# A change to a kernel

A Trainium2 kernel in raw Bass. Each change is traced through the code before it is run; then its result is given, and at the end why.

## The inputs

The reference program's inputs, by name, type and shape:

~~~text
x: float32 [4, 256, 128]
ctx_1024: float32 [4, 256, 128]
_lenS2: int32 [4]
L0_attn_lower_bound: float32 [128]
L0_attn_attn_norm_w: float32 [128]
L0_attn_w_i: float32 [128, 128]
L0_attn_w_f: float32 [128, 128]
L0_attn_w_g: float32 [128, 128]
L0_attn_g_norm_w: float32 [128]
L0_attn_w_o: float32 [128, 128]
L0_attn_mlp_norm_w: float32 [128]
L0_attn_w_gate: float32 [704, 128]
L0_attn_w_down: float32 [128, 352]
L0_xattn_W: float32 [128, 128]
L0_xattn_b: float32 [128]
L0_ffn_W1: float32 [8, 128, 512]
L0_ffn_b1: float32 [8, 512]
L0_ffn_W2: float32 [8, 512, 128]
L0_ffn_b2: float32 [8, 128]
L0_ffn_Wr: float32 [128, 8]
L0_ffn_br: float32 [8]
~~~

## The kernel

This version passes the check below. Parts that the changes do not touch are left out, as marked.

~~~python
import concourse.bass as bass
from concourse import mybir
from contextlib import ExitStack
BATCH, SEQ, D = 4, 256, 128
P = 128
TILES = SEQ // P
INNER = 352
EXPERTS, HIDDEN = 8, 512
CHUNKS = HIDDEN // P
BITLINEAR = ("w_i", "w_f", "w_g", "w_o")
EPS = 1e-6
LN_EPS = 1e-5
CLIP = 1e-5
QMAX = 127.0
ROUND = 1.5 * 2.0 ** 23
SCALE = float(D) ** -0.5
NEG = -1e13
PAIR, PAIRS, HBANKS, YBANKS = 2, BATCH // 2, 2, 2
X_UP = 2.0 ** 11
W_TARGET = 2.0 ** 13
FC2_LAG, GELU_LAG, HIGH_LAG, LOW_LAG = 7, 1, 2, 3
STAGES = ("ctx", "in_u", "in_var", "in_q", "in_deq", "if", "sigmoids", "g", "scan", "gain", "o", "out_var", "out_q",
          "res", "mlp_var", "mlp_q", "gate0", "gate1", "zsq0", "gate2", "zsq1", "gate3", "zsq2", "zsq3", "z_var",
          "z_q0", "z_q1", "z_q2", "z_q3", "down", "x1", "scores", "softmax", "turn", "attend", "ln2", "x2", "x2_lo",
          "router", "weigh", "bias2")
def hi_on_act(k, e, c):
    return k == 1
def lo_on_pool(k, e, c):
    return k == 0 or c % 2 == 0
# ... lines 30 to 35 left out
PAIR_LAG = 12
def schedule():
    def experts(k, between=()):
        out, units, done = [], EXPERTS * CHUNKS, 0
        for u in range(units + FC2_LAG):
            for what, lag in (("fc1", 0), ("gelu", GELU_LAG), ("high", HIGH_LAG), ("low", LOW_LAG), ("fc2", FC2_LAG)):
                if 0 <= u - lag < units:
                    out.append((what, k, *divmod(u - lag, CHUNKS)))
            if u >= FC2_LAG and (u - FC2_LAG) % CHUNKS == CHUNKS - 1:
                out.append(("combine", k, (u - FC2_LAG) // CHUNKS))
            n = min(len(between), (u + 1) * len(between) // (units - 1))
            out += between[done:n]
            done = n
        return out + [("final", k)]
    rows = [[("ab", k, stage) for stage in STAGES] for k in range(PAIRS)]
    squares = [("wsquare", m, e) for e in range(EXPERTS) for m in range(2)] + [("wnorm",)]
    splits = [("wsplit", m, e) for e in range(EXPERTS) for m in range(2)]
    order = [("masks", 0)]
    for n, stage in enumerate(rows[0]):
        order.append(stage)
        if n == 3:
            order.append(("ternary", 0))
        if n == 9:
            order += [("ternary", 1), ("masks", 1)]
        if n >= PAIR_LAG:
            order.append(rows[1][n - PAIR_LAG])
        if n >= 8 and squares:
            order.append(squares.pop(0))
        if n >= 25 and splits:
            order.append(splits.pop(0))
    order += splits
    return order + experts(0, rows[1][len(rows[0]) - PAIR_LAG:]) + experts(1)
SCHEDULE = schedule()
class Steps:
    def __init__(self, sem):
        self.sem, self.count = sem, 0
    def mark(self, instruction):
        instruction.then_inc(self.sem, 1)
        self.count += 1
        return self.count
def decoder_layer(nc, x, ctx_mem, pads, lower_bound, attn_norm_w, w_i, w_f, w_g, g_norm_w, w_o,
                  mlp_norm_w, w_gate, w_down, xattn_w, xattn_b, w1, b1, w2, b2, wr, br, out):
    fp32, bf16, fp16, int32 = mybir.dt.float32, mybir.dt.bfloat16, mybir.dt.float16, mybir.dt.int32
    ALU, ACT, AX = mybir.AluOpType, mybir.ActivationFunctionType, mybir.AxisListType.X
    AXY = mybir.AxisListType.XY
    PT = PAIR * TILES
    GATE_ROWS = 2 * INNER
    GATE_BLOCKS = -(-GATE_ROWS // P)
    GATE_TAIL = GATE_ROWS - (GATE_BLOCKS - 1) * P
    DOWN = [(c, min(P, INNER - c * P)) for c in range(-(-INNER // P))]
    WCOLS = 4 * D + GATE_BLOCKS * D + INNER
    WEIGHT_COLS = [(k * D, (k + 1) * D) for k in range(4)] + [(4 * D, 4 * D + GATE_BLOCKS * D), (WCOLS - INNER, WCOLS)]
    stack = ExitStack()
    with stack:
        def sb(name, shape, dt=fp32):
            return stack.enter_context(nc.sbuf_tensor(name, shape, dt))
        def pb(name, shape, dt=fp32):
            return stack.enter_context(nc.psum_tensor(name, shape, dt))
        def sem(name):
            return stack.enter_context(nc.semaphore(name))
# ... lines 96 to 100 left out
        kpos = sb("kpos", [P, SEQ])
# ... lines 102 to 106 left out
        GATE_AT, DOWN_AT = 4 * D, 4 * D + GATE_BLOCKS * D
        attn_raw = wraw[:, 0:GATE_AT].rearrange("p (k d) -> p k d", k=4)
# ... lines 109 to 119 left out
        norm_w = sb("norm_w", [P, 3, D])
        gw_half = sb("gw_half", [P, D])
        xb_bias = sb("xb_bias", [P, D])
        br_bc = sb("br_bc", [P, EXPERTS])
# ... lines 124 to 126 left out
        xw_raw = sb("xw_raw", [P, D])
        xw_T = sb("xw_T", [P, D])
        wr_sb = sb("wr_sb", [P, EXPERTS])
        b2_sb = sb("b2_sb", [EXPERTS, D])
        b1_rows = sb("b1_rows", [EXPERTS * CHUNKS, P])
        b1_T = sb("b1_T", [P, EXPERTS * CHUNKS])
        w_sb = [sb(f"w{m}_sb", [P, EXPERTS, HIDDEN]) for m in (1, 2)]
# ... lines 134 to 144 left out
        ctx = sb("ctx", [P, PAIRS, PT, D])
        pad_i = sb("pad_i", [P, BATCH], int32)
        pad_f = sb("pad_f", [P, BATCH])
        def pairs(name, shape, dt=fp32):
            return [sb(f"{name}_{k}", shape, dt) for k in range(PAIRS)]
        qneg = pairs("qneg", [P, PT])
        negmask = pairs("negmask", [P, PT, SEQ])
        NORMS = ("in", "out", "mlp", "z")
# ... lines 153 to 230 left out
        A = [pb(f"A{s}", [P, 512]) for s in range(PAIRS)]
        B = [pb(f"B{s}", [P, 512]) for s in range(PAIRS)]
        H = [pb(f"H{k}", [P, PAIR * SEQ]) for k in range(HBANKS)]
        Y = [pb(f"Y{k}", [P, PT, D]) for k in range(YBANKS)]
        Y0 = Y[0][:].rearrange("p j d -> p (j d)")
        x_loaded, ctx_loaded = [sem(f"x_loaded{k}") for k in range(PAIRS)], [sem(f"ctx_loaded{k}") for k in range(PAIRS)]
        pad_loaded = sem("pad_loaded")
        wattn_loaded, wgate_loaded, wdown_loaded = sem("wattn_loaded"), sem("wgate_loaded"), sem("wdown_loaded")
        norm_loaded, lb_loaded, small_loaded = sem("norm_loaded"), sem("lb_loaded"), sem("small_loaded")
        w_loaded = [[sem(f"w{m}_loaded{e}") for e in range(EXPERTS)] for m in (1, 2)]
        stored = sem("stored")
        pad_zeroed, pool_step, ident_ready, ones_ready = (
            sem("pad_zeroed"), sem("pool_step"), sem("ident_ready"), sem("ones_ready"))
        wabs_ready, wtot_ready, wscale_ready = sem("wabs_ready"), sem("wtot_ready"), sem("wscale_ready")
        wmagic_ready, wclip_ready, wT_ready, wT_moved = (
            sem("wmagic_ready"), sem("wclip_ready"), sem("wT_ready"), sem("wT_moved"))
# ... lines 247 to 252 left out
        squares = {into: {t: sem(f"squares_{into}_{t}") for t in NORMS} for into in ("ssx", "ssu")}
# ... lines 254 to 269 left out
        mask_ready, scores_done, sc_ready, prob_ready = sem("mask_ready"), sem("scores_done"), sem("sc_ready"), sem("prob_ready")
# ... lines 271 to 287 left out
        def rows_of(dram, k):
            return dram[PAIR * k:PAIR * (k + 1)].rearrange("r (j p) d -> p (r j) d", p=P)
        def every_tile(row):
            return row.unsqueeze(1).to_broadcast([P, PT, row.shape[1]])
# ... lines 292 to 305 left out
        @block.sync
        def _(sp):
            sp.dma_start(xt[:, 0], rows_of(x, 0)).then_inc(x_loaded[0], 16)
            for k, w in enumerate((w_i, w_f, w_g, w_o)):
                sp.dma_start(attn_raw[:, k, :], w).then_inc(wattn_loaded, 16)
            sp.dma_start(lb[:], lower_bound.rearrange("(p a) -> p a", a=1)).then_inc(lb_loaded, 16)
            sp.dma_start(xt[:, 1], rows_of(x, 1)).then_inc(x_loaded[1], 16)
            sp.wait_ge(pad_zeroed, 1)
            sp.dma_start(gate_raw[:, 0:GATE_BLOCKS - 1, :],
                         w_gate[0:(GATE_BLOCKS - 1) * P, :].rearrange("(k p) d -> p k d", p=P)).then_inc(wgate_loaded, 16)
            sp.dma_start(gate_raw[0:GATE_TAIL, GATE_BLOCKS - 1, :],
                         w_gate[(GATE_BLOCKS - 1) * P:GATE_ROWS, :]).then_inc(wgate_loaded, 16)
            sp.dma_start(down_raw, w_down).then_inc(wdown_loaded, 16)
            for e in range(EXPERTS):
                sp.dma_start(w_sb[0][:, e, :], w1[e]).then_inc(w_loaded[0][e], 16)
                sp.dma_start(w_sb[1][:, e, :].rearrange("p (c d) -> p c d", c=CHUNKS),
                             w2[e].rearrange("(c p) d -> p c d", p=P)).then_inc(w_loaded[1][e], 16)
            for k in range(PAIRS):
                for r in range(PAIR):
                    sp.wait_ge(out_ready, PT * k + TILES * (r + 1))
                    sp.dma_start(tiles_of(out, PAIR * k + r), acc[:, k, r * TILES:(r + 1) * TILES, :]).then_inc(stored, 16)
            sp.wait_ge(stored, 16 * BATCH)
        @block.gpsimd
        def _(pool):
# ... lines 330 to 343 left out
            pool.wait_ge(pool_step, n)
            step.mark(v.tensor_copy(qpos[:], qpos_i[:]))
            step.mark(v.tensor_copy(kpos[:], kpos_i[:]))
            pool.wait_ge(pad_loaded, 16)
            n = step.mark(v.tensor_copy(pad_f[:], pad_i[:]))
            pool.wait_ge(pool_step, n)
            pool.wait_ge(norm_loaded, 48)
            step.mark(v.tensor_scalar(gw_half[:], norm_w[:, 1, :], 0.5, None, ALU.mult))
            def masks(k):
                for r in range(PAIR):
                    g = PAIR * k + r
                    n = step.mark(v.tensor_scalar(qneg[k][:, r * TILES:(r + 1) * TILES], qpos[:], pad_f[:, g:g + 1], NEG / SCALE,
                                                  ALU.is_ge, ALU.mult))
                    pool.wait_ge(pool_step, n)
                    for j in range(r * TILES, (r + 1) * TILES):
                        v.tensor_scalar(negmask[k][:, j, :], kpos[:], pad_f[:, g:g + 1], qneg[k][:, j:j + 1],
                                        ALU.is_ge, ALU.mult).then_inc(mask_ready, 1)
            def root(t, k):
                pool.wait_ge(var_ready[t], k + 1)
                v.tensor_tensor(stat[k][t]["root"][:], stat[k][t]["var"][:], half[:], ALU.pow).then_inc(root_ready[t], 1)
# ... lines 364 to 366 left out
            def ab(k, stage):
                if stage == "in_var":
                    root("in", k)
                elif stage == "gain":
                    pool.wait_ge(sg_ready, k + 1)
                    v.tensor_tensor(gain[k][:], sg2[k][:], every_tile(gw_half[:]), ALU.mult).then_inc(gain_ready, 1)
                elif stage == "out_var":
                    root("out", k)
                elif stage == "mlp_var":
                    root("mlp", k)
                    pool.wait_ge(res_ready, PT * (k + 1))
                    v.tensor_tensor(xres[k], res[k][:], xt[:, k], ALU.add).then_inc(xres_ready, 1)
                elif stage == "z_var":
                    root("z", k)
                elif stage == "down":
                    inverse_root(0, k)
                elif stage == "x1":
                    pool.wait_ge(x1_ready, PT * (k + 1))
                    v.tensor_tensor(x1b[k][:], x1[k][:], every_tile(xb_bias[:]), ALU.add).then_inc(x1b_ready, 1)
                elif stage == "ln2":
                    inverse_root(1, k)
            def weights_norm():
                pool.wait_ge(wtot_moved, 1)
                v.tensor_tensor(w_norm[:], w_total[:], half[:, 0:2], ALU.pow).then_inc(wnorm_ready, 1)
            def split_weights(m, e):
                if m == 1:
                    pool.wait_ge(wup_ready, 1)
                    scaled = w_scaled[e % 2]
                    if e >= 2:
                        pool.wait_ge(w_lo_ready[m], e - 1)
                    n = step.mark(v.tensor_scalar(scaled[:], w_sb[m][:, e, :], w_up[:, m:m + 1], None, ALU.mult))
                    pool.wait_ge(pool_step, n)
                    pool.wait_ge(w_hi_ready[m], e + 1)
                    v.tensor_tensor(w_lo[m][:, e, :], scaled[:], w_hi[m][:, e, :], ALU.subtract).then_inc(w_lo_ready[m], 1)
            def hidden_low(k, e, c):
                n = (k * EXPERTS + e) * CHUNKS + c
                if lo_on_pool(k, e, c):
                    hi_wait(pool, n)
                    if n >= 2 * CHUNKS:
                        pool.wait_ge(fc2_done, n // CHUNKS - 1)
                    v.tensor_tensor(h_lo[:, e % 2, c, :], hid[:, c, :], h_hi[:, e % 2, c, :],
                                    ALU.subtract).then_inc(h_lo_pool, 1)
            def final(k):
                pool.wait_ge(ln_var[2], k + 1)
                v.tensor_tensor(frstd[:], flnv[:], fexp[:], ALU.pow).then_inc(ln_rstd[2], 1)
            for what in SCHEDULE:
                if what[0] == "ab":
                    ab(*what[1:])
                elif what[0] == "masks":
                    masks(what[1])
                elif what[0] == "wnorm":
                    weights_norm()
                elif what[0] == "wsplit":
                    split_weights(*what[1:])
                elif what[0] == "low":
                    hidden_low(*what[1:])
                elif what[0] == "final":
                    final(what[1])
        @block.scalar
        def _(act):
            a = nc.scalar
            for k, w in enumerate((attn_norm_w, g_norm_w, mlp_norm_w)):
                act.dma_start(norm_w[:, k, :], w.partition_broadcast(P)).then_inc(norm_loaded, 16)
            act.dma_start(pad_i[:], pads.partition_broadcast(P)).then_inc(pad_loaded, 16)
            for k in range(PAIRS):
                act.dma_start(ctx[:, k], rows_of(ctx_mem, k)).then_inc(ctx_loaded[k], 16)
            act.dma_start(xb_bias[:], xattn_b.partition_broadcast(P)).then_inc(small_loaded, 16)
            act.dma_start(br_bc[:], br.partition_broadcast(P)).then_inc(small_loaded, 16)
            act.dma_start(xw_raw[:], xattn_w).then_inc(small_loaded, 16)
            act.dma_start(wr_sb[:], wr).then_inc(small_loaded, 16)
            act.dma_start(b2_sb[:], b2).then_inc(small_loaded, 16)
            act.dma_start(b1_rows[:], b1.rearrange("e (c p) -> (e c) p", p=P)).then_inc(small_loaded, 16)
            def ternary(part):
                act.wait_ge(wscale_ready, part + 1)
                for k in ((0, 1, 2, 3), (4, 5))[part]:
                    lo, hi = WEIGHT_COLS[k]
                    a.activation(wmagic[:, lo:hi], wraw[:, lo:hi], ACT.Identity, bias=round_up[:],
                                 scale=wscale[:, k:k + 1]).then_inc(wmagic_ready, 1)
            def weights_square(m, e):
                act.wait_ge(w_loaded[m][e], 16)
                a.activation(w_lo[m][:, e, :], w_sb[m][:, e, :], ACT.Square,
                             accum_out=w_sumsq[:, m, e:e + 1]).then_inc(wsq_ready, 1)
            def split_weights(m, e):
                act.wait_ge(wup_ready, 1)
                a.activation(w_hi[m][:, e, :], w_sb[m][:, e, :], ACT.Copy, scale=w_up[:, m:m + 1]).then_inc(w_hi_ready[m], 1)
            def square_sums(t, k, source, into):
                for j in range(PT):
                    a.activation(junk[k][:, ("ssx", "ssu").index(into), j, :], source[:, j, :], ACT.Square,
                                 accum_out=stat[k][t][into][:, j:j + 1]).then_inc(squares[into][t], 1)
# ... lines 456 to 458 left out
            def ab(k, stage):
# ... lines 460 to 538 left out
                elif stage == "router":
                    act.wait_ge(lgt_ready, k + 1)
                    a.activation(tg[k][:], lgt[k][:], ACT.Tanh, scale=0.5).then_inc(tg_ready, 1)
                elif stage == "bias2":
                    act.wait_ge(gwT_ready, k + 1)
                    a.activation(gate_wT[k][:], B[k][0:EXPERTS, :], ACT.Copy).then_inc(gwT_moved, 1)
            def hidden(k, e, c):
                n = (k * EXPERTS + e) * CHUNKS + c
                act.wait_ge(fc1_done, n + 1)
                if n >= CHUNKS:
                    lo_wait(act, n - CHUNKS)
                    hi_wait(act, n - CHUNKS)
                a.activation(hid[:, c, :], H[n % HBANKS][:], ACT.Gelu, scale=w_down_scale[:, 0:1],
                             bias=b1_T[:, e * CHUNKS + c:e * CHUNKS + c + 1]).then_inc(gelu_done, 1)
            def hidden_high(k, e, c):
                n = (k * EXPERTS + e) * CHUNKS + c
                if hi_on_act(k, e, c):
                    act.wait_ge(gelu_done, n + 1)
                    if n >= 2 * CHUNKS:
                        act.wait_ge(fc2_done, n // CHUNKS - 1)
                    a.activation(h_hi[:, e % 2, c, :], hid[:, c, :], ACT.Copy).then_inc(h_hi_act, 1)
            for what in SCHEDULE:
                if what[0] == "ab":
                    ab(*what[1:])
                elif what[0] == "ternary":
                    ternary(what[1])
                elif what[0] == "wsquare":
                    weights_square(*what[1:])
                elif what[0] == "wsplit":
                    split_weights(*what[1:])
                elif what[0] == "gelu":
                    hidden(*what[1:])
                elif what[0] == "high":
                    hidden_high(*what[1:])
        @block.vector
        def _(dve):
# ... lines 575 to 578 left out
            def ternary_means(part):
                if part == 0:
                    dve.wait_ge(wattn_loaded, 64)
                    v.tensor_reduce(wabs[:, 0:4], attn_raw, AX, ALU.add, apply_absolute_value=True).then_inc(wabs_ready, 1)
                    cols, size = (0, 4), D * D
                else:
                    dve.wait_ge(wgate_loaded, 32)
                    v.tensor_reduce(wabs[:, 4:5], gate_raw, AXY, ALU.add, apply_absolute_value=True).then_inc(wabs_ready, 1)
                    dve.wait_ge(wdown_loaded, 16)
                    v.tensor_reduce(wabs[:, 5:6], down_raw, AX, ALU.add, apply_absolute_value=True).then_inc(wabs_ready, 1)
                    cols, size, bank = (4, 6), D * INNER, Y[1]
                dve.wait_ge(wtot_ready, part + 1)
                if part == 0:
                    n = step.mark(v.tensor_scalar(wmean[:, 0:4], Y[1][:, 0, 0:4], 1.0 / size, CLIP, ALU.mult, ALU.max))
                else:
                    step.mark(v.tensor_scalar(wmean[:, 4:5], Y[1][:, 0, 4:5], 0.5 / size, CLIP, ALU.mult, ALU.max))
                    n = step.mark(v.tensor_scalar(wmean[:, 5:6], Y[1][:, 0, 5:6], 1.0 / size, CLIP, ALU.mult, ALU.max))
                dve.wait_ge(vec_step, n)
                v.reciprocal(wscale[:, cols[0]:cols[1]], wmean[:, cols[0]:cols[1]]).then_inc(wscale_ready, 1)
                if part == 0:
                    dve.wait_ge(lb_loaded, 16)
                    step.mark(v.tensor_scalar(half_mean[:], wmean[:, 0:2], 0.5, None, ALU.mult))
                    n = step.mark(v.tensor_scalar(f_gain[:], lb[:], -0.5, 0.5, ALU.mult, ALU.add))
                    dve.wait_ge(vec_step, n)
                    step.mark(v.tensor_scalar(f_base[:], lb[:], f_gain[:], None, ALU.add))
                    n = step.mark(v.tensor_scalar(omf_bias[:], half_mean[:, 0:1], f_gain[:], None, ALU.mult))
                    dve.wait_ge(vec_step, n)
                    v.tensor_scalar(omf_scale[:], omf_bias[:], -1.0, None, ALU.mult).then_inc(omf_set, 1)
            def ternary_clip(part):
                for k in ((0, 1, 2, 3), (4, 5))[part]:
                    lo, hi = WEIGHT_COLS[k]
                    dve.wait_ge(wmagic_ready, k + 1)
                    v.tensor_scalar(wmagic[:, lo:hi], wmagic[:, lo:hi], ROUND + 1.0, ROUND - 1.0,
                                    ALU.min, ALU.max).then_inc(wclip_ready, 1)
            def ternary_move(part):
                if part == 0:
                    dve.wait_ge(wT_ready, 1)
                    v.tensor_scalar(attn_T[:], H[0][:], -ROUND, None, ALU.add).then_inc(wT_moved, 1)
                    return
                dve.wait_ge(wT_ready, 2)
                v.tensor_scalar(gate_T[:, 0:512], H[1][:], -ROUND, None, ALU.add).then_inc(wT_moved, 1)
                dve.wait_ge(wT_ready, 3)
                v.tensor_scalar(gate_T[:, 512:GATE_ROWS], Y0[:, 0:GATE_ROWS - 512], -ROUND, None, ALU.add).then_inc(wT_moved, 1)
                dve.wait_ge(wT_ready, 4)
                for c, rows in DOWN:
                    last = v.tensor_scalar(down_T[0:rows, c, :], H[0][0:rows, c * D:(c + 1) * D], -ROUND, None, ALU.add)
                last.then_inc(wT_moved, 1)
                dve.wait_ge(wT_ready, 5)
                v.tensor_copy(xw_T[:], H[1][:, 0:D])
                v.tensor_copy(b1_T[:], H[1][:, D:D + EXPERTS * CHUNKS]).then_inc(wT_moved, 1)
            def weights_power():
                dve.wait_ge(wsq_ready, 2 * EXPERTS)
                v.tensor_reduce(w_sum[:], w_sumsq[:], AX, ALU.add).then_inc(wsum_ready, 1)
                dve.wait_ge(wsum_done, 1)
                v.tensor_copy(w_total[:], Y[1][:, 0, 0:2]).then_inc(wtot_moved, 1)
            def weights_scale():
                dve.wait_ge(wnorm_ready, 1)
                n = step.mark(v.tensor_scalar(w_norm[:], w_norm[:], 1e-30, None, ALU.max))
                dve.wait_ge(vec_step, n)
                n = step.mark(v.tensor_scalar(w_power[:].bitcast(int32), w_norm[:].bitcast(int32), 0x7F800000, None,
                                              ALU.bitwise_and))
                dve.wait_ge(vec_step, n)
                n = step.mark(v.reciprocal(w_up[:], w_power[:]))
                step.mark(v.tensor_scalar(w_down_scale[:, 0:1], w_power[:, 0:1], 1.0 / (W_TARGET * X_UP), None, ALU.mult))
                step.mark(v.tensor_scalar(w_down_scale[:, 1:2], w_power[:, 1:2], 1.0 / W_TARGET, None, ALU.mult))
                dve.wait_ge(vec_step, n)
                v.tensor_scalar(w_up[:], w_up[:], W_TARGET, None, ALU.mult).then_inc(wup_ready, 1)
            def split_weights(m, e):
                if m == 0:
                    dve.wait_ge(wup_ready, 1)
                    dve.wait_ge(w_hi_ready[m], e + 1)
                    v.scalar_tensor_tensor(w_lo[m][:, e, :], w_sb[m][:, e, :], w_up[:, m:m + 1], w_hi[m][:, e, :],
                                           ALU.mult, ALU.subtract).then_inc(w_lo_ready[m], 1)
            def peak(t, k, source):
                made["peak", t, k] = step.mark(v.tensor_reduce(stat[k][t]["peak"][:], source, AX, ALU.max,
                                                               apply_absolute_value=True))
# ... lines 655 to 680 left out
                    n = step.mark(v.scalar_tensor_tensor(s["step"][:], s["root"][:], CLIP / QMAX, s["peakq"][:], ALU.mult, ALU.max))
# ... lines 682 to 696 left out
                return v.scalar_tensor_tensor(into[:], s["step"][:], scalar, s["rroot"][:], ALU.mult, ALU.mult)
# ... lines 698 to 711 left out
            def ab(k, stage):
                if stage == "in_u":
                    dve.wait_ge(x_loaded[k], 16)
                    dve.wait_ge(norm_loaded, 48)
                    v.tensor_tensor(u[k][:], xt[:, k], every_tile(norm_w[:, 0, :]), ALU.mult).then_inc(u_ready["in"], 1)
                    dve.wait_ge(u_ready["in"], k + 1)
                    peak("in", k, u[k][:])
# ... lines 719 to 762 left out
                elif stage == "res":
# ... lines 764 to 766 left out
                        v.scalar_tensor_tensor(res[k][:, j, :], A[k][:, j * D:(j + 1) * D], deq_o[k][:, j:j + 1],
                                               xt[:, k, j, :], ALU.mult, ALU.add).then_inc(res_ready, 1)
                    dve.wait_ge(res_ready, PT * (k + 1))
                    v.tensor_tensor(u[k][:], res[k][:], every_tile(norm_w[:, 2, :]), ALU.mult).then_inc(u_ready["mlp"], 1)
                    dve.wait_ge(u_ready["mlp"], k + 1)
                    peak("mlp", k, u[k][:])
                elif stage == "mlp_var":
# ... lines 774 to 878 left out
            def hidden_low(k, e, c):
                n = (k * EXPERTS + e) * CHUNKS + c
                if not lo_on_pool(k, e, c):
                    hi_wait(dve, n)
                    if n >= 2 * CHUNKS:
                        dve.wait_ge(fc2_done, n // CHUNKS - 1)
                    v.tensor_tensor(h_lo[:, e % 2, c, :], hid[:, c, :], h_hi[:, e % 2, c, :],
                                    ALU.subtract).then_inc(h_lo_vec, 1)
            def combine(k, e):
                n = k * EXPERTS + e
                if e == 0:
                    dve.wait_ge(acc_started, k + 1)
                    dve.wait_ge(gates_ready, k + 1)
                dve.wait_ge(fc2_done, n + 1)
                for j in range(PT):
                    if e:
                        dve.wait_ge(combined, PT * (n - 1) + j + 1)
                    v.scalar_tensor_tensor(acc[:, k, j, :], Y[n % YBANKS][:, j, :], gate_s[:, k, j, e:e + 1], acc[:, k, j, :],
                                           ALU.mult, ALU.add).then_inc(combined, 1)
            def final(k):
                dve.wait_ge(combined, PT * EXPERTS * (k + 1))
                for j in range(PT):
                    n = step.mark(v.bn_stats(fbn[:, j, :], acc[:, k, j, :]))
                dve.wait_ge(vec_step, n)
                for j in range(PT):
                    n = step.mark(v.bn_aggr(fmv[:, j, :], fbn[:, j, :]))
                dve.wait_ge(vec_step, n)
                v.tensor_scalar(flnv[:], fmv[:, :, 1], LN_EPS, None, ALU.add).then_inc(ln_var[2], 1)
                dve.wait_ge(ln_rstd[2], k + 1)
                for j in range(PT):
                    v.tensor_scalar(acc[:, k, j, :], acc[:, k, j, :], fmv[:, j, 0:1], frstd[:, j:j + 1],
                                    ALU.subtract, ALU.mult).then_inc(out_ready, 1)
            for what in SCHEDULE:
                if what[0] == "ab":
                    ab(*what[1:])
                elif what[0] == "ternary":
                    ternary_means(what[1])
                    ternary_clip(what[1])
                    ternary_move(what[1])
                elif what[0] == "wnorm":
                    weights_power()
                    weights_scale()
                elif what[0] == "wsplit":
                    split_weights(*what[1:])
                elif what[0] == "high":
                    hidden_high(*what[1:])
                elif what[0] == "low":
                    hidden_low(*what[1:])
                elif what[0] == "combine":
                    combine(what[1], what[2])
                elif what[0] == "final":
                    final(what[1])
        @block.tensor
        def _(pe):
            t_ = nc.tensor
            pe.wait_ge(ident_ready, 1)
            pe.wait_ge(ones_ready, 1)
            def ternary(part):
                pe.wait_ge(wabs_ready, (1, 3)[part])
                cols = ((0, 4), (4, 6))[part]
                if part:
                    pe.wait_ge(wT_moved, 1)
                    pe.wait_ge(wscale_ready, 1)
                t_.matmul(Y[1][:, 0, cols[0]:cols[1]], ones[:], wabs[:, cols[0]:cols[1]], start=True, stop=True).then_inc(wtot_ready, 1)
                if part == 0:
                    for k in range(4):
                        pe.wait_ge(wclip_ready, k + 1)
                        last = t_.transpose(H[0][:, k * D:(k + 1) * D], wmagic[:, k * D:(k + 1) * D], ident[:])
                    last.then_inc(wT_ready, 1)
                    return
                pe.wait_ge(wclip_ready, 6)
                for k in range(4):
                    last = t_.transpose(H[1][:, k * P:(k + 1) * P], wmagic[:, GATE_AT + k * D:GATE_AT + (k + 1) * D], ident[:])
                last.then_inc(wT_ready, 1)
                t_.transpose(Y0[:, 0:P], wmagic[:, GATE_AT + 4 * D:GATE_AT + 5 * D], ident[:])
                t_.transpose(Y0[:, P:P + GATE_TAIL], wmagic[0:GATE_TAIL, GATE_AT + 5 * D:GATE_AT + 6 * D],
                             ident[0:GATE_TAIL, 0:GATE_TAIL]).then_inc(wT_ready, 1)
                for c, rows in DOWN:
                    last = t_.transpose(H[0][0:rows, c * D:(c + 1) * D], wmagic[:, DOWN_AT + c * P:DOWN_AT + c * P + rows], ident[:])
                last.then_inc(wT_ready, 1)
                pe.wait_ge(small_loaded, 16 * 6)
                pe.wait_ge(wT_moved, 2)
                t_.transpose(H[1][:, 0:D], xw_raw[:], ident[:])
                t_.transpose(H[1][:, D:D + EXPERTS * CHUNKS], b1_rows[:],
                             ident[0:EXPERTS * CHUNKS, 0:EXPERTS * CHUNKS]).then_inc(wT_ready, 1)
# ... lines 964 to 967 left out
            def ab(k, stage):
# ... lines 969 to 1083 left out
                        last = t_.matmul(A[k][:, j * EXPERTS:(j + 1) * EXPERTS], x2_T[k][:, j * P:(j + 1) * P], wr_sb[:],
                                         start=True, stop=True)
                    last.then_inc(logits_done, 1)
                elif stage == "bias2":
                    pe.wait_ge(gatew_ready, k + 1)
                    for j in range(PT):
                        last = t_.transpose(B[k][0:EXPERTS, j * P:(j + 1) * P], gate_w[k][:, j, :], ident[:])
                    last.then_inc(gwT_ready, 1)
                    pe.wait_ge(gwT_moved, k + 1)
                    for j in range(PT):
                        last = t_.matmul(A[k][:, j * D:(j + 1) * D], gate_wT[k][:, j * P:(j + 1) * P], b2_sb[:], start=True, stop=True)
                    last.then_inc(b2_done, 1)
            def weights_sum():
                pe.wait_ge(wsum_ready, 1)
                pe.wait_ge(wscale_ready, 2)
                t_.matmul(Y[1][:, 0, 0:2], ones[:], w_sum[:], start=True, stop=True).then_inc(wsum_done, 1)
# ... lines 1100 to 1133 left out
                                     stop=(c == CHUNKS - 1))
                if j == PT - 1:
                    last.then_inc(fc2_done, 1)
            for what in SCHEDULE:
                if what[0] == "ab":
                    ab(*what[1:])
                elif what[0] == "ternary":
                    ternary(what[1])
                elif what[0] == "wnorm":
                    weights_sum()
                elif what[0] == "fc1":
                    fc1(*what[1:])
                elif what[0] == "fc2":
                    fc2(*what[1:])
_NAMES = ["x", "ctx_1024", "_lenS2", "L0_attn_lower_bound", "L0_attn_attn_norm_w", "L0_attn_w_i", "L0_attn_w_f",
# ... lines 1149 to 1151 left out
def kernel(**inputs):
# ... lines 1153 to 1157 left out
    for name in _NAMES:
        a = np.ascontiguousarray(inputs[name])
        arrays[f"in_{name}"] = a
        args.append(nc.dram_tensor(f"in_{name}", a.shape, mybir.dt.from_np(a.dtype), kind="ExternalInput").ap())
    out = nc.dram_tensor("out", (BATCH, SEQ, D), mybir.dt.float32, kind="ExternalOutput")
# ... lines 1163 to 1166 left out
~~~

## The check

Each version is built for the chip and then run in the instruction-level simulator with its race detector on. The run must end, and the outputs must be finite and agree with the reference within bounds. A version can fail by a data race, a semaphore race, a deadlock, NaN or inf, wrong values, a read of memory that it has not written, or a refusal by the build. The simulator fills memory that was never written with NaN and refuses most reads of bytes that still belong to an earlier tile.

## Change 1, to the kernel above

~~~diff
--- before.py
+++ after.py
@@ -16,13 +16,16 @@
 SCALE = float(D) ** -0.5
 NEG = -1e13
 PAIR, PAIRS, HBANKS, YBANKS = 2, BATCH // 2, 2, 2
+WLOAD = 2
+PT = PAIR * TILES
+TERNARY = ((0, 1, 2, 3), (4, 5))
 X_UP = 2.0 ** 11
 W_TARGET = 2.0 ** 13
 FC2_LAG, GELU_LAG, HIGH_LAG, LOW_LAG = 7, 1, 2, 3
 STAGES = ("ctx", "in_u", "in_var", "in_q", "in_deq", "if", "sigmoids", "g", "scan", "gain", "o", "out_var", "out_q",
           "res", "mlp_var", "mlp_q", "gate0", "gate1", "zsq0", "gate2", "zsq1", "gate3", "zsq2", "zsq3", "z_var",
           "z_q0", "z_q1", "z_q2", "z_q3", "down", "x1", "scores", "softmax", "turn", "attend", "ln2", "x2", "x2_lo",
-          "router", "weigh", "bias2")
+          "router", "weigh", "turn_gates", "bias2")
 def hi_on_act(k, e, c):
     return k == 1
 def lo_on_pool(k, e, c):
@@ -48,24 +51,26 @@
             done = n
         return out + [("final", k)]
     rows = [[("ab", k, stage) for stage in STAGES] for k in range(PAIRS)]
-    squares = [("wsquare", m, e) for e in range(EXPERTS) for m in range(2)] + [("wnorm",)]
-    splits = [("wsplit", m, e) for e in range(EXPERTS) for m in range(2)]
-    order = [("masks", 0)]
+    squares = [("wsquare", m, e) for e in range(EXPERTS) for m in range(2)] + [("sum_w",), ("total_w",), ("root_w",), ("scale_w",)]
+    splits = [(w, m, e) for e in range(EXPERTS) for m in range(2) for w in ("whigh", "wlow")]
+    order = [("setup",)] + [("masks", 0, h) for h in range(PT)]
     for n, stage in enumerate(rows[0]):
         order.append(stage)
         if n == 3:
-            order.append(("ternary", 0))
+            order += [("means", 0), ("mean_w", 0), ("round", 0), ("turn_w", 0)]
         if n == 9:
-            order += [("ternary", 1), ("masks", 1)]
+            order += [("means", 1), ("mean_w", 1), ("round", 1), ("turn_w", 1)] + [("masks", 1, h) for h in range(PT)]
         if n >= PAIR_LAG:
             order.append(rows[1][n - PAIR_LAG])
         if n >= 8 and squares:
             order.append(squares.pop(0))
-        if n >= 25 and splits:
-            order.append(splits.pop(0))
+        elif n >= 25 and splits:
+            order += [splits.pop(0), splits.pop(0)]
     order += splits
     return order + experts(0, rows[1][len(rows[0]) - PAIR_LAG:]) + experts(1)
 SCHEDULE = schedule()
+def order_of(engine):
+    return SCHEDULE
 class Steps:
     def __init__(self, sem):
         self.sem, self.count = sem, 0
@@ -78,7 +83,6 @@
     fp32, bf16, fp16, int32 = mybir.dt.float32, mybir.dt.bfloat16, mybir.dt.float16, mybir.dt.int32
     ALU, ACT, AX = mybir.AluOpType, mybir.ActivationFunctionType, mybir.AxisListType.X
     AXY = mybir.AxisListType.XY
-    PT = PAIR * TILES
     GATE_ROWS = 2 * INNER
     GATE_BLOCKS = -(-GATE_ROWS // P)
     GATE_TAIL = GATE_ROWS - (GATE_BLOCKS - 1) * P
@@ -236,8 +240,9 @@
         x_loaded, ctx_loaded = [sem(f"x_loaded{k}") for k in range(PAIRS)], [sem(f"ctx_loaded{k}") for k in range(PAIRS)]
         pad_loaded = sem("pad_loaded")
         wattn_loaded, wgate_loaded, wdown_loaded = sem("wattn_loaded"), sem("wgate_loaded"), sem("wdown_loaded")
-        norm_loaded, lb_loaded, small_loaded = sem("norm_loaded"), sem("lb_loaded"), sem("small_loaded")
-        w_loaded = [[sem(f"w{m}_loaded{e}") for e in range(EXPERTS)] for m in (1, 2)]
+        lb_loaded, small_loaded = sem("lb_loaded"), sem("small_loaded")
+        norm_loaded = [sem(f"norm_loaded{n}") for n in range(3)]
+        w_loaded = [[sem(f"w{m}_loaded{n}") for n in range(EXPERTS // WLOAD)] for m in (1, 2)]
         stored = sem("stored")
         pad_zeroed, pool_step, ident_ready, ones_ready = (
             sem("pad_zeroed"), sem("pool_step"), sem("ident_ready"), sem("ones_ready"))
@@ -306,9 +311,11 @@
         @block.sync
         def _(sp):
             sp.dma_start(xt[:, 0], rows_of(x, 0)).then_inc(x_loaded[0], 16)
-            for k, w in enumerate((w_i, w_f, w_g, w_o)):
-                sp.dma_start(attn_raw[:, k, :], w).then_inc(wattn_loaded, 16)
+            sp.dma_start(attn_raw[:, 0, :], w_i).then_inc(wattn_loaded, 16)
+            sp.dma_start(attn_raw[:, 1, :], w_f).then_inc(wattn_loaded, 16)
             sp.dma_start(lb[:], lower_bound.rearrange("(p a) -> p a", a=1)).then_inc(lb_loaded, 16)
+            sp.dma_start(pad_i[:], pads.partition_broadcast(P)).then_inc(pad_loaded, 16)
+            sp.dma_start(norm_w[:, 1, :], g_norm_w.partition_broadcast(P)).then_inc(norm_loaded[1], 16)
             sp.dma_start(xt[:, 1], rows_of(x, 1)).then_inc(x_loaded[1], 16)
             sp.wait_ge(pad_zeroed, 1)
             sp.dma_start(gate_raw[:, 0:GATE_BLOCKS - 1, :],
@@ -316,10 +323,20 @@
             sp.dma_start(gate_raw[0:GATE_TAIL, GATE_BLOCKS - 1, :],
                          w_gate[(GATE_BLOCKS - 1) * P:GATE_ROWS, :]).then_inc(wgate_loaded, 16)
             sp.dma_start(down_raw, w_down).then_inc(wdown_loaded, 16)
-            for e in range(EXPERTS):
-                sp.dma_start(w_sb[0][:, e, :], w1[e]).then_inc(w_loaded[0][e], 16)
-                sp.dma_start(w_sb[1][:, e, :].rearrange("p (c d) -> p c d", c=CHUNKS),
-                             w2[e].rearrange("(c p) d -> p c d", p=P)).then_inc(w_loaded[1][e], 16)
+            sp.dma_start(norm_w[:, 2, :], mlp_norm_w.partition_broadcast(P)).then_inc(norm_loaded[2], 16)
+            sp.dma_start(ctx[:, 1], rows_of(ctx_mem, 1)).then_inc(ctx_loaded[1], 16)
+            for n in range(EXPERTS // WLOAD):
+                es = slice(n * WLOAD, (n + 1) * WLOAD)
+                sp.dma_start(w_sb[0][:, es, :], w1[es].rearrange("e p h -> p e h")).then_inc(w_loaded[0][n], 16)
+                sp.dma_start(w_sb[1][:, es, :].rearrange("p e (c d) -> p e c d", c=CHUNKS),
+                             w2[es].rearrange("e (c p) d -> p e c d", p=P)).then_inc(w_loaded[1][n], 16)
+                if n == 0:
+                    sp.dma_start(b1_rows[:], b1.rearrange("e (c p) -> (e c) p", p=P)).then_inc(small_loaded, 16)
+                    sp.dma_start(xw_raw[:], xattn_w).then_inc(small_loaded, 16)
+                    sp.dma_start(xb_bias[:], xattn_b.partition_broadcast(P)).then_inc(small_loaded, 16)
+            sp.dma_start(br_bc[:], br.partition_broadcast(P)).then_inc(small_loaded, 16)
+            sp.dma_start(wr_sb[:], wr).then_inc(small_loaded, 16)
+            sp.dma_start(b2_sb[:], b2).then_inc(small_loaded, 16)
             for k in range(PAIRS):
                 for r in range(PAIR):
                     sp.wait_ge(out_ready, PT * k + TILES * (r + 1))
@@ -344,20 +361,21 @@
             pool.wait_ge(pool_step, n)
             step.mark(v.tensor_copy(qpos[:], qpos_i[:]))
             step.mark(v.tensor_copy(kpos[:], kpos_i[:]))
-            pool.wait_ge(pad_loaded, 16)
-            n = step.mark(v.tensor_copy(pad_f[:], pad_i[:]))
-            pool.wait_ge(pool_step, n)
-            pool.wait_ge(norm_loaded, 48)
-            step.mark(v.tensor_scalar(gw_half[:], norm_w[:, 1, :], 0.5, None, ALU.mult))
-            def masks(k):
-                for r in range(PAIR):
-                    g = PAIR * k + r
+            def setup():
+                pool.wait_ge(pad_loaded, 16)
+                n = step.mark(v.tensor_copy(pad_f[:], pad_i[:]))
+                pool.wait_ge(pool_step, n)
+                pool.wait_ge(norm_loaded[1], 16)
+                step.mark(v.tensor_scalar(gw_half[:], norm_w[:, 1, :], 0.5, None, ALU.mult))
+            def masks(k, h):
+                r, j = divmod(h, TILES)
+                g = PAIR * k + r
+                if j == 0:
                     n = step.mark(v.tensor_scalar(qneg[k][:, r * TILES:(r + 1) * TILES], qpos[:], pad_f[:, g:g + 1], NEG / SCALE,
                                                   ALU.is_ge, ALU.mult))
                     pool.wait_ge(pool_step, n)
-                    for j in range(r * TILES, (r + 1) * TILES):
-                        v.tensor_scalar(negmask[k][:, j, :], kpos[:], pad_f[:, g:g + 1], qneg[k][:, j:j + 1],
-                                        ALU.is_ge, ALU.mult).then_inc(mask_ready, 1)
+                v.tensor_scalar(negmask[k][:, h, :], kpos[:], pad_f[:, g:g + 1], qneg[k][:, h:h + 1],
+                                ALU.is_ge, ALU.mult).then_inc(mask_ready, 1)
             def root(t, k):
                 pool.wait_ge(var_ready[t], k + 1)
                 v.tensor_tensor(stat[k][t]["root"][:], stat[k][t]["var"][:], half[:], ALU.pow).then_inc(root_ready[t], 1)
@@ -388,7 +406,7 @@
             def weights_norm():
                 pool.wait_ge(wtot_moved, 1)
                 v.tensor_tensor(w_norm[:], w_total[:], half[:, 0:2], ALU.pow).then_inc(wnorm_ready, 1)
-            def split_weights(m, e):
+            def split_low(m, e):
                 if m == 1:
                     pool.wait_ge(wup_ready, 1)
                     scaled = w_scaled[e % 2]
@@ -409,44 +427,39 @@
             def final(k):
                 pool.wait_ge(ln_var[2], k + 1)
                 v.tensor_tensor(frstd[:], flnv[:], fexp[:], ALU.pow).then_inc(ln_rstd[2], 1)
-            for what in SCHEDULE:
+            for what in order_of("Pool"):
                 if what[0] == "ab":
                     ab(*what[1:])
+                elif what[0] == "setup":
+                    setup()
                 elif what[0] == "masks":
-                    masks(what[1])
-                elif what[0] == "wnorm":
+                    masks(*what[1:])
+                elif what[0] == "root_w":
                     weights_norm()
-                elif what[0] == "wsplit":
-                    split_weights(*what[1:])
+                elif what[0] == "wlow":
+                    split_low(*what[1:])
                 elif what[0] == "low":
                     hidden_low(*what[1:])
                 elif what[0] == "final":
-                    final(what[1])
+                    final(*what[1:])
         @block.scalar
         def _(act):
             a = nc.scalar
-            for k, w in enumerate((attn_norm_w, g_norm_w, mlp_norm_w)):
-                act.dma_start(norm_w[:, k, :], w.partition_broadcast(P)).then_inc(norm_loaded, 16)
-            act.dma_start(pad_i[:], pads.partition_broadcast(P)).then_inc(pad_loaded, 16)
-            for k in range(PAIRS):
-                act.dma_start(ctx[:, k], rows_of(ctx_mem, k)).then_inc(ctx_loaded[k], 16)
-            act.dma_start(xb_bias[:], xattn_b.partition_broadcast(P)).then_inc(small_loaded, 16)
-            act.dma_start(br_bc[:], br.partition_broadcast(P)).then_inc(small_loaded, 16)
-            act.dma_start(xw_raw[:], xattn_w).then_inc(small_loaded, 16)
-            act.dma_start(wr_sb[:], wr).then_inc(small_loaded, 16)
-            act.dma_start(b2_sb[:], b2).then_inc(small_loaded, 16)
-            act.dma_start(b1_rows[:], b1.rearrange("e (c p) -> (e c) p", p=P)).then_inc(small_loaded, 16)
-            def ternary(part):
+            act.dma_start(norm_w[:, 0, :], attn_norm_w.partition_broadcast(P)).then_inc(norm_loaded[0], 16)
+            act.dma_start(attn_raw[:, 2, :], w_g).then_inc(wattn_loaded, 16)
+            act.dma_start(attn_raw[:, 3, :], w_o).then_inc(wattn_loaded, 16)
+            act.dma_start(ctx[:, 0], rows_of(ctx_mem, 0)).then_inc(ctx_loaded[0], 16)
+            def ternary_round(part):
                 act.wait_ge(wscale_ready, part + 1)
-                for k in ((0, 1, 2, 3), (4, 5))[part]:
+                for k in TERNARY[part]:
                     lo, hi = WEIGHT_COLS[k]
                     a.activation(wmagic[:, lo:hi], wraw[:, lo:hi], ACT.Identity, bias=round_up[:],
                                  scale=wscale[:, k:k + 1]).then_inc(wmagic_ready, 1)
             def weights_square(m, e):
-                act.wait_ge(w_loaded[m][e], 16)
+                act.wait_ge(w_loaded[m][e // WLOAD], 16)
                 a.activation(w_lo[m][:, e, :], w_sb[m][:, e, :], ACT.Square,
                              accum_out=w_sumsq[:, m, e:e + 1]).then_inc(wsq_ready, 1)
-            def split_weights(m, e):
+            def split_high(m, e):
                 act.wait_ge(wup_ready, 1)
                 a.activation(w_hi[m][:, e, :], w_sb[m][:, e, :], ACT.Copy, scale=w_up[:, m:m + 1]).then_inc(w_hi_ready[m], 1)
             def square_sums(t, k, source, into):
@@ -539,7 +552,7 @@
                 elif stage == "router":
                     act.wait_ge(lgt_ready, k + 1)
                     a.activation(tg[k][:], lgt[k][:], ACT.Tanh, scale=0.5).then_inc(tg_ready, 1)
-                elif stage == "bias2":
+                elif stage == "turn_gates":
                     act.wait_ge(gwT_ready, k + 1)
                     a.activation(gate_wT[k][:], B[k][0:EXPERTS, :], ACT.Copy).then_inc(gwT_moved, 1)
             def hidden(k, e, c):
@@ -557,15 +570,15 @@
                     if n >= 2 * CHUNKS:
                         act.wait_ge(fc2_done, n // CHUNKS - 1)
                     a.activation(h_hi[:, e % 2, c, :], hid[:, c, :], ACT.Copy).then_inc(h_hi_act, 1)
-            for what in SCHEDULE:
+            for what in order_of("ACT"):
                 if what[0] == "ab":
                     ab(*what[1:])
-                elif what[0] == "ternary":
-                    ternary(what[1])
+                elif what[0] == "round":
+                    ternary_round(*what[1:])
                 elif what[0] == "wsquare":
                     weights_square(*what[1:])
-                elif what[0] == "wsplit":
-                    split_weights(*what[1:])
+                elif what[0] == "whigh":
+                    split_high(*what[1:])
                 elif what[0] == "gelu":
                     hidden(*what[1:])
                 elif what[0] == "high":
@@ -580,13 +593,13 @@
                 if part == 0:
                     dve.wait_ge(wattn_loaded, 64)
                     v.tensor_reduce(wabs[:, 0:4], attn_raw, AX, ALU.add, apply_absolute_value=True).then_inc(wabs_ready, 1)
-                    cols, size = (0, 4), D * D
                 else:
                     dve.wait_ge(wgate_loaded, 32)
                     v.tensor_reduce(wabs[:, 4:5], gate_raw, AXY, ALU.add, apply_absolute_value=True).then_inc(wabs_ready, 1)
                     dve.wait_ge(wdown_loaded, 16)
                     v.tensor_reduce(wabs[:, 5:6], down_raw, AX, ALU.add, apply_absolute_value=True).then_inc(wabs_ready, 1)
-                    cols, size, bank = (4, 6), D * INNER, Y[1]
+            def ternary_scales(part):
+                cols, size = (((0, 4), D * D), ((4, 6), D * INNER))[part]
                 dve.wait_ge(wtot_ready, part + 1)
                 if part == 0:
                     n = step.mark(v.tensor_scalar(wmean[:, 0:4], Y[1][:, 0, 0:4], 1.0 / size, CLIP, ALU.mult, ALU.max))
@@ -605,7 +618,7 @@
                     dve.wait_ge(vec_step, n)
                     v.tensor_scalar(omf_scale[:], omf_bias[:], -1.0, None, ALU.mult).then_inc(omf_set, 1)
             def ternary_clip(part):
-                for k in ((0, 1, 2, 3), (4, 5))[part]:
+                for k in TERNARY[part]:
                     lo, hi = WEIGHT_COLS[k]
                     dve.wait_ge(wmagic_ready, k + 1)
                     v.tensor_scalar(wmagic[:, lo:hi], wmagic[:, lo:hi], ROUND + 1.0, ROUND - 1.0,
@@ -629,6 +642,7 @@
             def weights_power():
                 dve.wait_ge(wsq_ready, 2 * EXPERTS)
                 v.tensor_reduce(w_sum[:], w_sumsq[:], AX, ALU.add).then_inc(wsum_ready, 1)
+            def weights_total():
                 dve.wait_ge(wsum_done, 1)
                 v.tensor_copy(w_total[:], Y[1][:, 0, 0:2]).then_inc(wtot_moved, 1)
             def weights_scale():
@@ -643,7 +657,7 @@
                 step.mark(v.tensor_scalar(w_down_scale[:, 1:2], w_power[:, 1:2], 1.0 / W_TARGET, None, ALU.mult))
                 dve.wait_ge(vec_step, n)
                 v.tensor_scalar(w_up[:], w_up[:], W_TARGET, None, ALU.mult).then_inc(wup_ready, 1)
-            def split_weights(m, e):
+            def split_low(m, e):
                 if m == 0:
                     dve.wait_ge(wup_ready, 1)
                     dve.wait_ge(w_hi_ready[m], e + 1)
@@ -712,7 +726,7 @@
             def ab(k, stage):
                 if stage == "in_u":
                     dve.wait_ge(x_loaded[k], 16)
-                    dve.wait_ge(norm_loaded, 48)
+                    dve.wait_ge(norm_loaded[0], 16)
                     v.tensor_tensor(u[k][:], xt[:, k], every_tile(norm_w[:, 0, :]), ALU.mult).then_inc(u_ready["in"], 1)
                     dve.wait_ge(u_ready["in"], k + 1)
                     peak("in", k, u[k][:])
@@ -767,6 +781,7 @@
                         v.scalar_tensor_tensor(res[k][:, j, :], A[k][:, j * D:(j + 1) * D], deq_o[k][:, j:j + 1],
                                                xt[:, k, j, :], ALU.mult, ALU.add).then_inc(res_ready, 1)
                     dve.wait_ge(res_ready, PT * (k + 1))
+                    dve.wait_ge(norm_loaded[2], 16)
                     v.tensor_tensor(u[k][:], res[k][:], every_tile(norm_w[:, 2, :]), ALU.mult).then_inc(u_ready["mlp"], 1)
                     dve.wait_ge(u_ready["mlp"], k + 1)
                     peak("mlp", k, u[k][:])
@@ -908,38 +923,45 @@
                 for j in range(PT):
                     v.tensor_scalar(acc[:, k, j, :], acc[:, k, j, :], fmv[:, j, 0:1], frstd[:, j:j + 1],
                                     ALU.subtract, ALU.mult).then_inc(out_ready, 1)
-            for what in SCHEDULE:
+            for what in order_of("DVE"):
                 if what[0] == "ab":
                     ab(*what[1:])
-                elif what[0] == "ternary":
-                    ternary_means(what[1])
-                    ternary_clip(what[1])
-                    ternary_move(what[1])
-                elif what[0] == "wnorm":
+                elif what[0] == "means":
+                    ternary_means(*what[1:])
+                elif what[0] == "mean_w":
+                    ternary_scales(*what[1:])
+                elif what[0] == "round":
+                    ternary_clip(*what[1:])
+                elif what[0] == "turn_w":
+                    ternary_move(*what[1:])
+                elif what[0] == "sum_w":
                     weights_power()
+                elif what[0] == "total_w":
+                    weights_total()
+                elif what[0] == "scale_w":
                     weights_scale()
-                elif what[0] == "wsplit":
-                    split_weights(*what[1:])
+                elif what[0] == "wlow":
+                    split_low(*what[1:])
                 elif what[0] == "high":
                     hidden_high(*what[1:])
                 elif what[0] == "low":
                     hidden_low(*what[1:])
                 elif what[0] == "combine":
-                    combine(what[1], what[2])
+                    combine(*what[1:])
                 elif what[0] == "final":
-                    final(what[1])
+                    final(*what[1:])
         @block.tensor
         def _(pe):
             t_ = nc.tensor
             pe.wait_ge(ident_ready, 1)
             pe.wait_ge(ones_ready, 1)
-            def ternary(part):
+            def ternary_sums(part):
                 pe.wait_ge(wabs_ready, (1, 3)[part])
                 cols = ((0, 4), (4, 6))[part]
                 if part:
-                    pe.wait_ge(wT_moved, 1)
                     pe.wait_ge(wscale_ready, 1)
                 t_.matmul(Y[1][:, 0, cols[0]:cols[1]], ones[:], wabs[:, cols[0]:cols[1]], start=True, stop=True).then_inc(wtot_ready, 1)
+            def ternary_turn(part):
                 if part == 0:
                     for k in range(4):
                         pe.wait_ge(wclip_ready, k + 1)
@@ -947,6 +969,7 @@
                     last.then_inc(wT_ready, 1)
                     return
                 pe.wait_ge(wclip_ready, 6)
+                pe.wait_ge(wT_moved, 1)
                 for k in range(4):
                     last = t_.transpose(H[1][:, k * P:(k + 1) * P], wmagic[:, GATE_AT + k * D:GATE_AT + (k + 1) * D], ident[:])
                 last.then_inc(wT_ready, 1)
@@ -1084,11 +1107,12 @@
                         last = t_.matmul(A[k][:, j * EXPERTS:(j + 1) * EXPERTS], x2_T[k][:, j * P:(j + 1) * P], wr_sb[:],
                                          start=True, stop=True)
                     last.then_inc(logits_done, 1)
-                elif stage == "bias2":
+                elif stage == "turn_gates":
                     pe.wait_ge(gatew_ready, k + 1)
                     for j in range(PT):
                         last = t_.transpose(B[k][0:EXPERTS, j * P:(j + 1) * P], gate_w[k][:, j, :], ident[:])
                     last.then_inc(gwT_ready, 1)
+                elif stage == "bias2":
                     pe.wait_ge(gwT_moved, k + 1)
                     for j in range(PT):
                         last = t_.matmul(A[k][:, j * D:(j + 1) * D], gate_wT[k][:, j * P:(j + 1) * P], b2_sb[:], start=True, stop=True)
@@ -1134,12 +1158,14 @@
                                      stop=(c == CHUNKS - 1))
                 if j == PT - 1:
                     last.then_inc(fc2_done, 1)
-            for what in SCHEDULE:
+            for what in order_of("PE"):
                 if what[0] == "ab":
                     ab(*what[1:])
-                elif what[0] == "ternary":
-                    ternary(what[1])
-                elif what[0] == "wnorm":
+                elif what[0] == "means":
+                    ternary_sums(*what[1:])
+                elif what[0] == "turn_w":
+                    ternary_turn(*what[1:])
+                elif what[0] == "sum_w":
                     weights_sum()
                 elif what[0] == "fc1":
                     fc1(*what[1:])
~~~

### Trace

1. Hunks in order.
- Constants: `PT` moves to module level, `WLOAD` and `TERNARY` are new there, and stage `turn_gates` goes before `bias2`.
- `schedule()`: `wnorm` becomes four items, `wsplit` becomes `whigh`/`wlow`, `ternary` becomes four items, and masks go out per tile. `order_of` returns `SCHEDULE`.
- Semaphores: `norm_loaded` becomes a list of 3, and `w_loaded` has one entry per two experts.
- SP and ACT: loads are redistributed and merged.
- Pool: `setup`, `masks(k, h)`, `split_low`.
- ACT: `ternary_round`, `split_high`, `turn_gates`.
- DVE: `ternary_scales`, `weights_total`, new norm waits.
- PE: `ternary_sums`/`ternary_turn` with the `wT_moved` wait moved, and `turn_gates` split from `bias2`.

2. Names. `PT = PAIR * TILES` = 2*2 = 4 stands after `TILES` and `PAIR` and before the `schedule()` call. The local `PT` is gone and nested functions read the global. `bank` in `ternary_means` had no printed reader. Every new item name has its handler: `setup` (Pool), `means` (DVE, PE), `mean_w` (DVE), `round` (ACT, DVE), `turn_w` (DVE, PE), `sum_w` (DVE, PE), `total_w` and `scale_w` (DVE), `root_w` (Pool), `whigh` (ACT), `wlow` (DVE, Pool). Tuple lengths fit the starred calls, for example `("combine", k, e)` and `("masks", 0, h)`.

3. Schedule by hand. There are 42 stages, indices 0 to 41. `squares` has 16 + 4 = 20 items, popped at n = 8..27: `sum_w` at 24, `total_w` 25, `root_w` 26, `scale_w` 27. The `elif` starts splits at n = 28, two entries each, so n = 28..41 takes 28 of 32. The last four (e = 7, both m) go out by `order += splits`, before any expert. `rows[1]` gives indices 0..29 in the loop, and `rows[1][30:]` (12 stages from `x1` on) go between experts. Its last cut, u = 30, gives 31*12//31 = 12. Nothing is lost or doubled.

4. Does the four-way split of the weight norm deadlock? DVE `sum_w` waits `wsq_ready` 16; ACT has its sixteen squares at n = 8..23. PE waits `wsum_ready` 1 and `wscale_ready` 2, both from earlier or the same item. DVE `total_w` waits `wsum_done` from n = 24, Pool `root_w` waits `wtot_moved` from 25, and DVE `scale_w` waits `wnorm_ready` from 26. ACT `whigh` waits `wup_ready` from 27. Every one of these edges points backwards in the shared order, so they add no cycle.

5. Is `Y[1]` safe between `weights_sum` at n = 24 and `v.tensor_copy(w_total[:], Y[1][:, 0, 0:2])` at n = 25? On PE the items between are `z_q0` of pair 0 and `res` of pair 1. The printed `res` reads `A[k]`. The bank that `z_q0` transposes into is in left-out lines. The gate stages of pair 0 end at n = 21 and pair 1's `gate0` comes at n = 28, both outside the window. No printed line puts a `Y[1]` write there, so this is a residual risk and not a finding.

6. Can `fc2` later overwrite `Y[1]` before that copy? The printed chain is `w_total` → `w_norm` → `w_down_scale`/`w_up` → `wup_ready` → `w_hi_ready`, and the hidden layer takes `scale=w_down_scale[:, 0:1]` after it. The copy precedes any expert's hidden values.

7. The ternary sums lose `wT_moved` 1. The part 1 matmul writes `Y[1][:, 0, 4:6]`, while DVE's earlier reader of that bank is the `wmean[:, 0:4]` op. DVE waits on its step before the reciprocal that raises `wscale_ready` to 1, and PE still has `pe.wait_ge(wscale_ready, 1)`. So the bank is free. `wT_moved` 1 protects `H[0]` from the DOWN transposes, and it now stands after `pe.wait_ge(wclip_ready, 6)`, ahead of all part 1 transposes. It is met by DVE's `turn_w` 0, an earlier item. Closed.

8. Weight loads. For n = 0, es = 0:2; for n = 1, 2:4; for n = 3, 6:8. `w_sb[0][:, es, :]` is [128, 2, 512] and the source `e p h -> p e h` is [128, 2, 512]. For w2 both sides are [128, 2, 4, 128]. In the source, e steps 512*128 = 65536 elements and c steps 16384, so 4*16384 equals the e step and the two dims fold into one; the SBUF side is contiguous per partition. SBUF partitions come from dim 0, as the Trainium skill's DMA rules demand. The last dim is contiguous, giving about a thousand runs over 16 engines, far below 65,535 each.
ACT waits `w_loaded[m][e // WLOAD]` at 16: e = 0 and 1 use entry 0, e = 7 uses entry 3, one DMA per semaphore. DVE and Pool read `w_sb` after `wup_ready`, which rests on all sixteen squares.

9. Shared load semaphores. The Trainium skill's DMA page says two DMAs in flight on one semaphore make partial counts meaningless. `wattn_loaded` gets 2*16 from SP and 2*16 from ACT, and DVE waits 64, the full sum. `small_loaded` gets b1_rows, xw_raw, xb_bias, br_bc, wr_sb and b2_sb, which is 6*16 = 96, and PE waits `16 * 6`. `norm_loaded[0..2]` have one DMA each and waits of 16. These can only pass with all data in.

10. Readers of `norm_w`: slice 0 in `in_u` after `norm_loaded[0]`, slice 1 on Pool after `norm_loaded[1]`, and slice 2 in `res` after the new `dve.wait_ge(norm_loaded[2], 16)`, placed before the multiply. `pad_i` keeps `pad_loaded` 16. `xb_bias` is read by Pool in `x1` after `x1_ready`; the route through the transposed `xw_T` rests on PE's 96 wait, and that transpose is unchanged. Closed.

11. Can SP block? Its only early wait is `pad_zeroed`, raised by Pool. Pool's `setup` needs `pad_loaded` and `norm_loaded[1]`, both issued ahead of that wait. Its preamble is partly left out, but its order against `setup` is kept. `ctx[:, 1]` now follows `pad_zeroed`; no load needs compute beyond that.

12. Pool masks. h = 0: r = 0, j = 0, so `qneg` columns 0:2 are made and waited for. h = 1: j = 1, reading column 1 under the same wait. h = 2: r = 1, columns 2:4. h = 3 reads column 3. `mask_ready` still counts four per pair. `gw_half` is marked without its own wait, yet `masks(0, 0)` waits for a later `pool_step` count that includes it, long before `gain`. `kpos` and `qpos` are covered by the `pad_f` wait.

13. Weight splitting. `w_lo` holds the squares' junk; DVE and Pool overwrite it only after `wup_ready`. ACT increments `w_hi_ready[m]` in e order, and the waits are e + 1. For `w_scaled[e % 2]` with e = 2, the wait is `w_lo_ready[1]` >= 1, and for e = 7 it is 6. Each `whigh` precedes its `wlow`.

14. `turn_gates` and `bias2`. PE transposes into `B[k]` after `gatew_ready`, ACT copies on `gwT_ready` in the same item, and PE's `bias2` waits `gwT_moved` k + 1 before writing `A[k]`. Between them for k = 0 stand `z_q3` of pair 1 and one split pair. If DVE raised `gatew_ready` only in its own `bias2`, a cycle might arise, but that line is left out and the stage `weigh` comes before both. For k = 1 the two stages stay in order among the experts. The printed lines show no cycle.

15. Weighing. No certain fault stands. The riskiest new access is the later DVE read of `Y[1]` in `total_w`; its data is ordered by `dve.wait_ge(wsum_done, 1)`, with the unseen z transposes as the remaining doubt. Second is the part 1 sum in `Y[1]`, closed by `pe.wait_ge(wscale_ready, 1)`. The forecast is that the version passes; if it failed, a race over `Y[1]` would be the likeliest way.

Verdict before the run: it passes the check (chance of passing: 87 in 100).

### Result

The version passed the check.

## Why change 1 passed

A near version deadlocked:

~~~text
DeadlockException: Deadlock detected!
simulate(): machine quiescent with 27 timeline(s) still parked — deadlock:
  core 0 I-1266: parked on SemWait { wait: SyncWait { sync_type: semaphore, id: 136, ant_name: Some("wup_ready"), wait_mode: sem_ge_imm, wait_value: Some(1), wait_reg: None }, receive_overhead_ns: 11 }
  core 0 I-146: parked on SemWait { wait: SyncWait { sync_type: semaphore, id: 159, ant_name: Some("var_ready_mlp"), wait_mode: sem_ge_imm, wait_value: Some(2), wait_reg: None }, receive_overhead_ns: 35 }
[cut]
~~~

From that version to this one:

~~~diff
--- before.py
+++ after.py
@@ -65,5 +65,5 @@
         if n >= 8 and squares:
             order.append(squares.pop(0))
-        if n >= 25 and splits:
+        elif n >= 25 and splits:
             order += [splits.pop(0), splits.pop(0)]
     order += splits
~~~

`schedule()` emits one order that all engines follow, and this change lengthens the weight-norm chain. In the old kernel `squares` had 17 items, popped at n = 8 to 24, so `wnorm` preceded the first split at n = 25. Now it has 20, and `scale_w`, which raises `wup_ready`, comes at n = 27. `elif n >= 25 and splits` holds the splits back until `squares` is empty, so the first `whigh`/`wlow` pair comes at n = 28.

With `if`, that pair lands at n = 25, right after `total_w`. DVE's `split_low(0, 0)` then executes `dve.wait_ge(wup_ready, 1)`, while the only increment, `.then_inc(wup_ready, 1)` in `weights_scale`, stands later in the same DVE stream. DVE waits on itself, and ACT's `split_high` waits for the same value.

The message shows a wait for `wup_ready` 1; it names no engine, so DVE or ACT is likely. Its other line, `var_ready_mlp` 2, fits Pool's `root("mlp", 1)` at n = 26: Pool skips `wlow` for m = 0, then likely waits for a variance that the stalled engines cannot bring about.

The deciding rule comes from the code: a wait that an engine's own later instruction must satisfy never ends. The message confirms the stall.

The trace in hindsight. The deciding work is in steps 3 and 4: `scale_w` at n = 27, the first split at n = 28, so ACT's `whigh` wait points backwards. The recount agrees: 28 of 32 split entries inside the loop, four after it. Step 4 spoke only of ACT's `whigh`; DVE's `wlow` has the same wait and would block its own producer. Step 15 ranked `Y[1]` as the riskiest place, whereas the near version broke on the split order.



Steps 5 and 14 rested on left-out lines: which bank the z transposes use, and where `gatew_ready` is raised. Step 11's word that Pool raises `pad_zeroed` also did. The pass settles these for the simulator only; a chip run is not run.

To carry over. When one producer item in a shared static schedule is split into several, recount the slot of the last piece, which raises the semaphore, and check that every consumer item, above all one on the producer's own engine, is emitted after it.
